# A change to a kernel

A Trainium2 kernel in Tile for eight cores. Each change is traced through the code before it is run; then its result is given, and at the end why.

## The inputs

From the reference program:

~~~python
kernel_name = 'mk_decoder_postln_d1_seqx_r8_6158b8'
~~~

The reference program's inputs, by name, type and shape, before any split over the cores:

~~~text
x: bfloat16 [32, 64, 128]
ctx_1024: bfloat16 [32, 64, 128]
L0_attn_in_proj_w: bfloat16 [384, 128]
L0_attn_in_proj_b: bfloat16 [384]
L0_attn_out_proj_w: bfloat16 [128, 128]
L0_attn_out_proj_b: bfloat16 [128]
L0_xattn_Wq: bfloat16 [128, 128]
L0_xattn_bq: bfloat16 [128]
L0_xattn_Wk: bfloat16 [128, 128]
L0_xattn_bk: bfloat16 [128]
L0_xattn_Wv: bfloat16 [128, 128]
L0_xattn_bv: bfloat16 [128]
L0_xattn_Wo: bfloat16 [128, 128]
L0_xattn_bo: bfloat16 [128]
L0_ffn_sW1: bfloat16 [1, 128, 512]
L0_ffn_sb1: bfloat16 [1, 512]
L0_ffn_sW2: bfloat16 [1, 512, 128]
L0_ffn_sb2: bfloat16 [1, 128]
L0_ffn_rW1: bfloat16 [15, 128, 256]
L0_ffn_rb1: bfloat16 [15, 256]
L0_ffn_rW2: bfloat16 [15, 256, 128]
L0_ffn_rb2: bfloat16 [15, 128]
L0_ffn_gW: bfloat16 [128, 15]
L0_ffn_gb: bfloat16 [15]
~~~

## The kernel

This version passes the check below. Lines that stand in the diff are not repeated here, as marked.

~~~python
from concourse import mybir
import numpy as np
import ml_dtypes
AF = mybir.ActivationFunctionType
ALU = mybir.AluOpType
AX = mybir.AxisListType
BF = mybir.dt.bfloat16
F32 = mybir.dt.float32
EPS = 1e-5
def input_shard_spec():
    ax = ("core_a", "core_b", "hbm")
    return {"x": (None, ax, None), "ctx_1024": (ax, None, None)}
# ... lines 13 to 411 stand in the diff
~~~

## The check

Each version is built for the chip and then run in the instruction-level simulator with its race detector on. The run must end, and the outputs must be finite and agree with the reference within bounds. A version can fail by a data race, a semaphore race, a deadlock, NaN or inf, wrong values, a read of memory that it has not written, or a refusal by the build. The simulator fills memory that was never written with NaN and refuses most reads of bytes that still belong to an earlier tile. Tile gives a tile its slot at its first write; tiles of one tag take their slots in the order in which the code first writes them, while other ready work may be reordered; a deadlock over slots is found when the kernel is built. The race detector takes semaphore waits and drains, with what follows from them, as order. Queue order serves between TensorE's matmuls and transposes, except in the row-tile case below; on another engine it does not order a compute instruction's write after an earlier compute instruction's read, whatever the distance. It also counts as data races, when nothing orders them, two engines on one PSUM bank and 32-partition quadrant, reads included; two matmuls from different row tiles of one tiling mode into one bank and quadrant; and two Pool instructions in which different Q7 cores both read or both write the same 16 partitions, the cores being counted from each operand's start partition. A wait on an engine's compute instruction covers its earlier compute instructions. Most reads of SBUF or PSUM bytes last written under another tensor's name are refused, padding included.

## Change 1, to the kernel above

~~~diff
--- before.py
+++ after.py
@@ -13,399 +13,444 @@
 def _consts():
     p = np.arange(128)
     ident = np.eye(128)
-    negi = -np.eye(128)
     maskq = ((p[:, None] % 32) // 8 == np.arange(4)[None, :]).astype(np.float64)
-    selq = (p[:, None] % 32 == np.arange(32)[None, :]).astype(np.float64)
-    mask2 = (p[:, None] // 32 == np.arange(4)[None, :]).astype(np.float64)
     sel = np.zeros((128, 8, 32))
     for g in range(4):
         for b in range(8):
             sel[32 * g + b, b, :] = -1.0
-    parts = [ident, negi, maskq, selq, mask2, sel.reshape(128, 256), 2.0 * ident]
+    res = np.eye(128)
+    res[0:127, 127] = -1.0
+    res[127, :] = 0.0
+    parts = [ident, maskq, -ident, sel.reshape(128, 256), res, 2.0 * res]
     return np.concatenate(parts, axis=1).astype(ml_dtypes.bfloat16)
 def kernel(tc, ins, outs):
+    with tc.manual_schedule():
+        _body(tc, ins, outs)
+def _body(tc, ins, outs):
     nc = tc.nc
     out = outs[0]
-    MM = nc.tensor.matmul
+    V, A, G, SP = nc.vector, nc.scalar, nc.gpsimd, nc.sync
     def mm(o, l, r, start=True, stop=True, tp=None):
-        return MM(o, lhsT=l, rhs=r, start=start, stop=stop, skip_group_check=True, tile_position=tp)
-    cnp = _consts()
-    cd = nc.inline_tensor(cnp, name="kconsts")
+        return nc.tensor.matmul(o, lhsT=l, rhs=r, start=start, stop=stop, skip_group_check=True, tile_position=tp)
+    T = nc.tensor.transpose
+    cd = nc.inline_tensor(_consts(), name="kconsts")
     with tc.sbuf_pool(name="sb", bufs=1) as pool, tc.psum_pool(name="ps", bufs=1) as pp:
         def sb(name, shape, dt=BF):
             return pool.tile(shape, dt, name=name)
         def ps(name, shape, bank, dt=F32):
             return pp.tile(shape, dt, name=name, offset=2048 * bank)
-        nc.scalar.preload_act_table_set("natural_log_exp_and_others")
         xs = sb("xs", [128, 2, 128])
         xv = ins["x"].rearrange("s (t b) e -> t b s e", t=2)
-        for t in range(2):
-            nc.sync.dma_start(out=xs[:, t, :], in_=xv[t])
-        ct = sb("ct", [128, cnp.shape[1]])
-        nc.scalar.dma_start(out=ct[:], in_=cd[:, :])
+        ct = sb("ct", [128, 516])
         ws = sb("ws", [128, 3, 128])
-        nc.sync.dma_start(out=ws[:], in_=ins["L0_attn_in_proj_w"].rearrange("(k p) i -> p k i", p=128))
         inb = sb("inb", [1, 384])
-        nc.scalar.dma_start(out=inb[:], in_=ins["L0_attn_in_proj_b"][:].unsqueeze(0))
         cs = sb("cs", [128, 2, 128])
-        nc.sync.dma_start(out=cs[:], in_=ins["ctx_1024"].rearrange("n t e -> (n t) e").rearrange("(t p) e -> p t e", p=128))
         wos = sb("wos", [128, 128])
-        nc.sync.dma_start(out=wos[:], in_=ins["L0_attn_out_proj_w"][:, :])
+        wx = sb("wx", [128, 2, 128])
+        NW = 512 + 3840
+        W = sb("W", [128, NW + 144])
+        Wb = sb("Wb", [128, NW + 144])
+        bxt = sb("bxt", [16, 2, 4, 32])
+        wop = sb("wop", [128, 4, 128])
+        res = sb("res", [128, 2, 128])
         ob = sb("ob", [1, 128])
-        nc.gpsimd.dma_start(out=ob[:], in_=ins["L0_attn_out_proj_b"][:].unsqueeze(0))
-        wx = sb("wx", [128, 3, 128])
-        for i, k in enumerate(("q", "k", "v")):
-            nc.sync.dma_start(out=wx[:, i, :], in_=ins["L0_xattn_W" + k][:, :])
-        bxt = sb("bxt", [16, 3, 4, 32])
-        nc.vector.memset(bxt[:], 0.0)
-        for i, k in enumerate(("q", "k", "v")):
+        rb2 = sb("rb2", [15, 128])
+        w2s = sb("w2s", [128, 4, 128])
+        w2r = sb("w2r", [128, 15, 2, 128])
+        A.dma_start(out=ct[:], in_=cd[:, 0:516])
+        for t in range(2):
+            SP.dma_start(out=xs[:, t, :], in_=xv[t])
+        A.dma_start(out=inb[:], in_=ins["L0_attn_in_proj_b"][:].unsqueeze(0))
+        A.preload_act_table_set("natural_log_exp_and_others")
+        SP.dma_start(out=ws[:], in_=ins["L0_attn_in_proj_w"].rearrange("(k p) i -> p k i", p=128))
+        SP.dma_start(out=wos[:], in_=ins["L0_attn_out_proj_w"][:, :])
+        SP.dma_start(out=cs[:], in_=ins["ctx_1024"].rearrange("n t e -> (n t) e").rearrange("(t p) e -> p t e", p=128))
+        for i, k in enumerate(("k", "v")):
+            SP.dma_start(out=wx[:, i, :], in_=ins["L0_xattn_W" + k][:, :])
+        SP.dma_start(out=W[0:127, NW + 16:NW + 144], in_=ins["L0_xattn_Wq"][0:127, :])
+        SP.dma_start(out=Wb[0:127, NW + 16:NW + 144], in_=ins["L0_xattn_Wq"][127:128, :].to_broadcast([127, 128]))
+        SP.dma_start(out=W[0:127, 0:512], in_=ins["L0_ffn_sW1"][0, 0:127, :])
+        SP.dma_start(out=Wb[0:127, 0:512], in_=ins["L0_ffn_sW1"][0, 127:128, :].to_broadcast([127, 512]))
+        for e0, e1 in ((0, 7), (7, 15)):
+            c = slice(512 + 256 * e0, 512 + 256 * e1)
+            n = e1 - e0
+            SP.dma_start(out=W[0:127, c].rearrange("d (e f) -> d e f", e=n),
+                         in_=ins["L0_ffn_rW1"][e0:e1, 0:127, :].rearrange("e d f -> d e f"))
+            SP.dma_start(out=Wb[0:127, c].rearrange("d (e f) -> d e f", e=n),
+                         in_=ins["L0_ffn_rW1"][e0:e1, 127:128, :].rearrange("e d f -> d e f").to_broadcast([127, n, 256]))
+        SP.dma_start(out=w2s[:], in_=ins["L0_ffn_sW2"][0].rearrange("(p k) d -> p k d", k=4))
+        SP.dma_start(out=w2r[:], in_=ins["L0_ffn_rW2"].rearrange("e (p j) d -> p e j d", j=2))
+        ones = sb("ones", [1, 256])
+        V.memset(ones[:], 1.0)
+        epst = sb("epst", [128, 1], F32)
+        V.memset(epst[:], EPS)
+        mhalf = sb("mhalf", [128, 1], F32)
+        V.memset(mhalf[:], -0.5)
+        nm = sb("nm", [128, 4, 32])
+        V.memset(nm[:], 0.0)
+        vX = sb("vX", [128, 2, 4, 4, 9])
+        V.memset(vX[:, :, :, :, 8:9], 1.0)
+        x1n = sb("x1n", [128, 2, 128])
+        V.memset(x1n[:, :, 127:128], 1.0)
+        x2n = [sb(f"x2n{p}", [128, 128]) for p in range(2)]
+        for p in range(2):
+            V.memset(x2n[p][:, 127:128], 1.0)
+        V.memset(bxt[:], 0.0)
+        G.memset(wop[:], 0.0)
+        G.dma_start(out=ob[:], in_=ins["L0_attn_out_proj_b"][:].unsqueeze(0))
+        G.dma_start(out=W[127:128, NW + 16:NW + 144], in_=ins["L0_xattn_bq"][:].unsqueeze(0))
+        for i, k in enumerate(("k", "v")):
             src = ins["L0_xattn_b" + k].rearrange("(c d) -> c d", d=8)
-            nc.gpsimd.dma_start(out=bxt[:, i, :, 0:8], in_=src.unsqueeze(1).to_broadcast([16, 4, 8]))
-        wop = sb("wop", [128, 4, 128])
-        nc.gpsimd.memset(wop[:], 0.0)
+            G.dma_start(out=bxt[:, i, :, 0:8], in_=src.unsqueeze(1).to_broadcast([16, 4, 8]))
+        G.dma_start(out=res[0:127], in_=cd[0:127, 516:772].rearrange("p (a c) -> p a c", a=2))
+        G.dma_start(out=res[127:128, 0, :], in_=ins["L0_xattn_bo"][:].unsqueeze(0))
+        G.dma_start(out=res[127:128, 1, :], in_=ins["L0_ffn_sb2"][:, :])
         wo4 = ins["L0_xattn_Wo"].rearrange("(g c d) e -> g d c e", g=4, c=4)
         for g in range(4):
-            nc.gpsimd.dma_start(out=wop[32 * g:32 * g + 8, :, :], in_=wo4[g])
-        xbo = sb("xbo", [1, 128])
-        nc.gpsimd.dma_start(out=xbo[:], in_=ins["L0_xattn_bo"][:].unsqueeze(0))
-        gw = sb("gw", [128, 15])
-        nc.gpsimd.dma_start(out=gw[:], in_=ins["L0_ffn_gW"][:, :])
-        gb = sb("gb", [1, 15])
-        nc.gpsimd.dma_start(out=gb[:], in_=ins["L0_ffn_gb"][:].unsqueeze(0))
-        sb1 = sb("sb1", [1, 512])
-        nc.gpsimd.dma_start(out=sb1[:], in_=ins["L0_ffn_sb1"][:, :])
-        rb1 = sb("rb1", [1, 15 * 256])
-        nc.gpsimd.dma_start(out=rb1[:], in_=ins["L0_ffn_rb1"].rearrange("e f -> (e f)").unsqueeze(0))
-        sb2 = sb("sb2", [1, 128])
-        nc.gpsimd.dma_start(out=sb2[:], in_=ins["L0_ffn_sb2"][:, :])
-        rb2 = sb("rb2", [15, 128])
-        nc.gpsimd.dma_start(out=rb2[:], in_=ins["L0_ffn_rb2"][:, :])
-        w1s = sb("w1s", [128, 512])
-        nc.sync.dma_start(out=w1s[:], in_=ins["L0_ffn_sW1"][0])
-        w1r = sb("w1r", [128, 15, 256])
-        w2s = sb("w2s", [128, 4, 128])
-        w2r = sb("w2r", [128, 15, 2, 128])
-        nc.sync.dma_start(out=w1r[:], in_=ins["L0_ffn_rW1"].rearrange("e d f -> d e f"))
-        nc.sync.dma_start(out=w2s[:], in_=ins["L0_ffn_sW2"][0].rearrange("(p k) d -> p k d", k=4))
-        nc.sync.dma_start(out=w2r[:], in_=ins["L0_ffn_rW2"].rearrange("e (p j) d -> p e j d", j=2))
+            G.dma_start(out=wop[32 * g:32 * g + 8, :, :], in_=wo4[g])
+        G.dma_start(out=W[0:127, NW:NW + 15], in_=ins["L0_ffn_gW"][0:127, :])
+        G.dma_start(out=Wb[0:127, NW:NW + 15], in_=ins["L0_ffn_gW"][127:128, :].to_broadcast([127, 15]))
+        G.dma_start(out=W[127:128, NW:NW + 15], in_=ins["L0_ffn_gb"][:].unsqueeze(0))
+        G.dma_start(out=W[127:128, 0:512], in_=ins["L0_ffn_sb1"][:, :])
+        G.dma_start(out=W[127:128, 512:NW], in_=ins["L0_ffn_rb1"].rearrange("e f -> (e f)").unsqueeze(0))
+        G.dma_start(out=rb2[:], in_=ins["L0_ffn_rb2"][:, :])
+        def fold(a, b):
+            V.tensor_tensor(W[0:127, a:b], W[0:127, a:b], Wb[0:127, a:b], ALU.subtract)
         ident = ct[:, 0:128]
-        negi = ct[:, 128:256]
-        maskq = ct[:, 256:260]
-        selq = ct[:, 260:292]
-        mask2 = ct[:, 292:296]
-        sel = ct[:, 296:552]
-        ident2 = ct[:, 552:680]
-        ones = sb("ones", [1, 512])
-        nc.vector.memset(ones[:], 1.0)
+        maskq = ct[:, 128:132]
+        negi = ct[:, 132:260]
+        sel = ct[:, 260:516]
         maskf = sb("maskf", [128, 4], F32)
-        nc.vector.tensor_copy(maskf[:], maskq)
-        epst = sb("epst", [128, 1], F32)
-        nc.vector.memset(epst[:], EPS)
-        mhalf = sb("mhalf", [128, 1], F32)
-        nc.vector.memset(mhalf[:], -0.5)
-        pxT = ps("pxT", [128, 256], 4, BF)
-        for t in range(2):
-            nc.tensor.transpose(pxT[:, 128 * t:128 * t + 128], xs[:, t, :], ident)
+        V.tensor_copy(maskf[:], maskq)
         xT = sb("xT", [128, 256])
-        nc.vector.tensor_copy(xT[:], pxT[:])
-        pwT = ps("pwT", [128, 3, 128], 5, BF)
-        for k in range(3):
-            nc.tensor.transpose(pwT[:, k, :], ws[:, k, :], ident)
+        for t in range(2):
+            pxT = ps(f"pxT{t}", [128, 128], 4 if t == 0 else 2, BF)
+            T(pxT[:], xs[:, t, :], ident)
+            V.tensor_copy(xT[:, 128 * t:128 * t + 128], pxT[:])
+        pwT = ps("pwT", [128, 2, 128], 5, BF)
+        pwV = ps("pwV", [128, 128], 3, BF)
+        for k in range(2):
+            T(pwT[:, k, :], ws[:, k, :], ident)
+        T(pwV[:], ws[:, 2, :], ident)
         wT = sb("wT", [128, 3, 128])
-        nc.scalar.copy(wT[:], pwT[:])
+        A.copy(wT[:, 0:2], pwT[:])
+        V.tensor_copy(wT[:, 2], pwV[:])
         pQ = ps("pQ", [128, 256], 6)
-        mm(pQ[:], wT[:, 0, :], xT[:], stop=False)
-        mm(pQ[:], inb[:, 0:128], ones[:, 0:256], start=False)
         pK = ps("pK", [128, 256], 7)
-        mm(pK[:], wT[:, 1, :], xT[:], stop=False)
-        mm(pK[:], inb[:, 128:256], ones[:, 0:256], start=False)
         pV = ps("pV", [128, 2, 128], 4)
+        mm(pQ[:], inb[:, 0:128], ones[:, 0:256], stop=False)
+        mm(pK[:], inb[:, 128:256], ones[:, 0:256], stop=False)
+        mm(pQ[:], wT[:, 0, :], xT[:], start=False)
+        mm(pK[:], wT[:, 1, :], xT[:], start=False)
         for bh in range(2):
-            mm(pV[:, bh, :], xT[:, 128 * bh:128 * bh + 128], wT[:, 2, :], start=(bh == 0), stop=False)
-            mm(pV[:, bh, :], ones[:, 0:128], inb[:, 256:384], start=False)
+            mm(pV[:, bh, :], ones[:, 0:128], inb[:, 256:384], start=(bh == 0), stop=False)
+        for bh in range(2):
+            mm(pV[:, bh, :], xT[:, 128 * bh:128 * bh + 128], wT[:, 2, :], start=False)
         kT = sb("kT", [128, 8, 32])
-        nc.scalar.copy(kT[:].rearrange("p b s -> p (b s)"), pK[:])
         qbd = sb("qbd", [128, 8, 4, 32])
-        nc.vector.tensor_tensor(
-            qbd[:, :, 0:2].rearrange("p b h s -> p h b s"),
-            pQ[:].rearrange("p (b s) -> p b s", b=8).unsqueeze(1).to_broadcast([128, 2, 8, 32]),
-            maskq[:, 0:2].unsqueeze(2).unsqueeze(3).to_broadcast([128, 2, 8, 32]), ALU.mult)
+        pQv = pQ[:].rearrange("p (b s) -> p b s", b=8)
+        V.tensor_tensor(qbd[:, :, 0:2].rearrange("p b h s -> p h b s"), pQv.unsqueeze(1).to_broadcast([128, 2, 8, 32]),
+                        maskq[:, 0:2].unsqueeze(2).unsqueeze(3).to_broadcast([128, 2, 8, 32]), ALU.mult)
         for h in (2, 3):
-            nc.scalar.activation(qbd[:, :, h], pQ[:].rearrange("p (b s) -> p b s", b=8), AF.Copy, scale=maskf[:, h:h + 1])
-        vX = sb("vX", [128, 2, 4, 33])
-        nc.gpsimd.memset(vX[:, :, :, 32:33], 1.0)
-        nc.vector.tensor_copy(vX[:, :, :, 0:32], pV[:].rearrange("p a (h c) -> p a h c", h=4))
-        S1 = ps("S1", [128, 4, 512], 0)
+            A.activation(qbd[:, :, h], pQv, AF.Copy, scale=maskf[:, h:h + 1])
+        A.copy(kT[:].rearrange("p b s -> p (b s)"), pK[:])
+        wop_perm = sb("wosp", [128, 4, 4, 8])
+        G.tensor_copy(wop_perm[:], wos[:].rearrange("o (hq h d) -> o h hq d", hq=4, h=4))
+        pcT = ps("pcT", [128, 256], 3, BF)
+        for t in range(2):
+            T(pcT[:, 128 * t:128 * t + 128], cs[:, t, :], ident)
+        cT = sb("cT", [128, 256])
+        V.tensor_copy(cT[:], pcT[:])
+        V.tensor_copy(vX[:, :, :, :, 0:8], pV[:].rearrange("p a (q h d) -> p a q h d", q=4, h=4))
+        S1a = ps("S1a", [128, 4, 512], 0)
         for hq in range(4):
             r = slice(32 * hq, 32 * hq + 32)
             for b in range(8):
-                mm(S1[:, hq, 32 * b:32 * b + 32], qbd[r, b].rearrange("p h s -> p (h s)"), kT[r, b, :], tp=(32 * hq, 0))
-        nm = sb("nm", [128, 4, 32])
-        nc.gpsimd.memset(nm[:], 0.0)
+                mm(S1a[:, hq, 32 * b:32 * b + 32], qbd[r, b].rearrange("p h s -> p (h s)"), kT[r, b, :], tp=(32 * hq, 0))
+        poW = ps("poW", [128, 128], 5, BF)
+        T(poW[:], wop_perm[:].rearrange("o h q d -> o (h q d)"), ident)
+        owT = sb("owT", [128, 128])
+        A.copy(owT[:], poW[:])
+        S1b = ps("S1b", [128, 4, 512], 4)
+        for hq in range(4):
+            r = slice(32 * hq, 32 * hq + 32)
+            for bh in range(2):
+                for b4 in range(4):
+                    b = 4 * bh + b4
+                    mm(S1b[32 * b4:32 * b4 + 32, hq, 128 * bh:128 * bh + 128], kT[r, b, :],
+                       qbd[r, b].rearrange("p h s -> p (h s)"), start=(bh == 0), stop=False, tp=(32 * hq, 32 * b4))
         for a in range(2):
-            nc.vector.tensor_reduce(
-                nm[:, 2 * a:2 * a + 2, 0:8],
-                S1[:, 2 * a:2 * a + 2, 0:256].rearrange("p q (b k) -> p q b k", k=32), AX.X, ALU.max)
-        pnT = ps("pnT", [128, 128], 5, BF)
-        nc.tensor.transpose(pnT[:], nm[:].rearrange("p q b -> p (q b)"), ident)
+            V.tensor_reduce(nm[:, 2 * a:2 * a + 2, 0:8],
+                            S1a[:, 2 * a:2 * a + 2, 0:256].rearrange("p q (b k) -> p q b k", k=32), AX.X, ALU.max)
+        pnT = ps("pnT", [128, 128], 0, BF)
+        T(pnT[:], nm[:].rearrange("p q b -> p (q b)"), ident)
         nmT = sb("nmT", [128, 128])
-        nc.vector.tensor_copy(nmT[:], pnT[:])
+        V.tensor_copy(nmT[:], pnT[:])
         pT = sb("pT", [128, 4, 256])
         for hq in range(4):
             r = slice(32 * hq, 32 * hq + 32)
             for bh in range(2):
                 for b4 in range(4):
                     b = 4 * bh + b4
-                    mm(S1[32 * b4:32 * b4 + 32, hq, 256 + 128 * bh:384 + 128 * bh], kT[r, b, :],
-                       qbd[r, b].rearrange("p h s -> p (h s)"), start=(bh == 0), stop=False, tp=(32 * hq, 32 * b4))
-            for bh in range(2):
-                for b4 in range(4):
-                    b = 4 * bh + b4
-                    mm(S1[32 * b4:32 * b4 + 32, hq, 256 + 128 * bh:384 + 128 * bh], sel[r, 32 * b:32 * b + 32],
+                    mm(S1b[32 * b4:32 * b4 + 32, hq, 128 * bh:128 * bh + 128], sel[r, 32 * b:32 * b + 32],
                        nmT[r, :], start=False, tp=(32 * hq, 32 * b4))
         for a in range(2):
-            nc.scalar.activation(pT[:, 2 * a:2 * a + 2, :], S1[:, 2 * a:2 * a + 2, 256:512], AF.Exp, scale=8.0 ** -0.5)
-        A1 = ps("A1", [128, 4, 512], 4)
-        for b4 in range(4):
-            r = slice(32 * b4, 32 * b4 + 32)
+            A.activation(pT[:, 2 * a:2 * a + 2, :], S1b[:, 2 * a:2 * a + 2, 0:256], AF.Exp, scale=8.0 ** -0.5)
+        fold(NW + 16, NW + 144)
+        fold(0, 2304)
+        A1 = ps("A1", [128, 4, 512], 0)
+        for hq in range(4):
             for bh in range(2):
-                for hq in range(4):
-                    o = (bh * 4 + hq) * 33
-                    mm(A1[:, b4, o:o + 33], pT[r, hq, 128 * bh:128 * bh + 128], vX[r, bh, hq, :], tp=(32 * b4, 0))
-        Av = A1[:, :, 0:264].rearrange("p b (g c) -> p b g c", c=33)
+                o = (bh * 4 + hq) * 9
+                for h in range(4):
+                    for b4 in range(4):
+                        r = slice(32 * b4, 32 * b4 + 32)
+                        mm(A1[32 * h:32 * h + 32, b4, o:o + 9], pT[r, hq, 128 * bh + 32 * h:128 * bh + 32 * h + 32],
+                           vX[r, bh, hq, h, :], tp=(32 * b4, 32 * h))
+        pY = [ps(f"pY{t}", [128, 128], 4 + t) for t in range(2)]
+        for t in range(2):
+            mm(pY[t][:], xT[:, 128 * t:128 * t + 128], ident, stop=False)
+            mm(pY[t][:], ones[:, 0:128], ob[:], start=False, stop=False)
+        Av = A1[:, :, 0:72].rearrange("p b (t q c) -> p b t q c", t=2, q=4)
         rc = sb("rc", [128, 4, 8], F32)
-        nc.vector.reciprocal(rc[:], Av[:, :, :, 32])
-        rm = sb("rm", [128, 32, 4], F32)
-        nc.vector.tensor_tensor(rm[:], rc[:].rearrange("p b g -> p (b g)").unsqueeze(2).to_broadcast([128, 32, 4]),
-                                mask2.unsqueeze(1).to_broadcast([128, 32, 4]), ALU.mult)
-        om = sb("om", [128, 4, 8, 4, 8])
-        pO = ps("pO", [128, 8, 32], 0)
-        for b4 in range(4):
-            nc.vector.tensor_tensor(om[:, b4], Av[:, b4, :, 0:32].rearrange("p g (h d) -> p g h d", h=4),
-                                    rm[:, 8 * b4:8 * b4 + 8, :].unsqueeze(3).to_broadcast([128, 8, 4, 8]), ALU.mult)
-            for bh in range(2):
-                mm(pO[:, 4 * bh + b4, :], om[:, b4, 4 * bh:4 * bh + 4].rearrange("p g h d -> p (g h d)"), selq,
-                   start=(b4 == 0 and bh == 0))
-        oT = sb("oT", [128, 256])
-        nc.scalar.copy(oT[:], pO[:].rearrange("p b s -> p (b s)"))
-        poW = ps("poW", [128, 128], 3, BF)
-        nc.tensor.transpose(poW[:], wos[:], ident)
-        owT = sb("owT", [128, 128])
-        nc.scalar.copy(owT[:], poW[:])
-        def layernorm(y, T, dst, st_name, on_act=False):
-            st = sb(st_name + "s", [128, T, 6], F32)
-            mv = sb(st_name + "m", [128, T, 2], F32)
-            for t in range(T):
-                nc.vector.bn_stats(st[:, t, :], y[t])
-                nc.vector.bn_aggr(mv[:, t, :], st[:, t, :])
-            rs = sb(st_name + "r", [128, T], F32)
-            if on_act:
-                nc.scalar.activation(rs[:], mv[:, :, 1], AF.Ln, bias=epst[:])
-                nc.scalar.activation(rs[:], rs[:], AF.Exp, scale=-0.5)
-            else:
-                ve = sb(st_name + "v", [128, T], F32)
-                nc.vector.tensor_scalar(ve[:], mv[:, :, 1], EPS, None, ALU.add)
-                nc.gpsimd.tensor_tensor(rs[:], ve[:], mhalf[:].to_broadcast([128, T]), ALU.pow)
-            for t in range(T):
-                nc.vector.tensor_scalar(dst[t], y[t], mv[:, t, 0:1], rs[:, t:t + 1], ALU.subtract, ALU.mult)
-        pY = ps("pY", [128, 2, 128], 1)
-        for t in range(2):
-            mm(pY[:, t, :], xT[:, 128 * t:128 * t + 128], ident, start=(t == 0), stop=False)
-            mm(pY[:, t, :], ones[:, 0:128], ob[:], start=False, stop=False)
-        for t in range(2):
-            mm(pY[:, t, :], oT[:, 128 * t:128 * t + 128], owT[:], start=False)
-        x1n = sb("x1n", [128, 2, 128])
-        layernorm([pY[:, 0, :], pY[:, 1, :]], 2, [x1n[:, 0, :], x1n[:, 1, :]], "l1", on_act=True)
-        px1 = ps("px1", [128, 256], 2, BF)
-        for t in range(2):
-            nc.tensor.transpose(px1[:, 128 * t:128 * t + 128], x1n[:, t, :], ident)
+        V.reciprocal(rc[:], Av[:, :, :, :, 8].rearrange("p b t q -> p b (t q)"))
+        om = sb("om", [128, 2, 4, 4, 8])
+        oT = sb("oT", [128, 2, 128])
+        for t in range(2):
+            V.tensor_tensor(om[:, t], Av[:, :, t, :, 0:8],
+                            rc[:, :, 4 * t:4 * t + 4].unsqueeze(3).to_broadcast([128, 4, 4, 8]), ALU.mult)
+            V.transpose(oT[:, t, :], om[:, t].rearrange("p b q d -> p (b q d)"))
+            mm(pY[t][:], oT[:, t, :], owT[:], start=False)
+        def heads8(pt, wsrc, src, bias=None):
+            if bias is not None:
+                for k in range(2):
+                    mm(pt[:, 8 * k:8 * k + 8, :], bias, ct[0:16, 8 * k:8 * k + 8].unsqueeze(2).to_broadcast([16, 8, 64]), stop=False)
+            for c in range(16):
+                for j in range(4):
+                    mm(pt[32 * j:32 * j + 8, c, :], wsrc[:, 8 * c:8 * c + 8], src(j),
+                       start=(bias is None and c % 8 == 0), tp=(0, 32 * j))
+        cTv = cT[:].rearrange("e (n hh j r) -> e n hh j r", n=4, hh=4, j=4)
+        csrc = lambda j: cTv[:, :, :, j, :].rearrange("e n hh r -> e (n hh) r")
+        pKx = ps("pKx", [128, 16, 64], 0)
+        heads8(pKx, wx[:, 0], csrc, bxt[:, 0].rearrange("c j d -> c (j d)"))
+        st = sb("l1s", [128, 2, 6], F32)
+        mv = sb("l1m", [128, 2, 2], F32)
+        rs = sb("l1r", [128, 2], F32)
+        for t in range(2):
+            V.bn_stats(st[:, t, :], pY[t][:])
+            V.bn_aggr(mv[:, t, :], st[:, t, :])
+            A.activation(rs[:, t:t + 1], mv[:, t, 1:2], AF.Ln, bias=epst[:])
+            A.activation(rs[:, t:t + 1], rs[:, t:t + 1], AF.Exp, scale=-0.5)
         x1s = sb("x1s", [128, 256])
-        nc.vector.tensor_copy(x1s[:].rearrange("p (s b) -> p s b", b=8), px1[:].rearrange("p (b s) -> p s b", b=8))
+        x1sv = x1s[:].rearrange("e (s b) -> e b s", b=8)
+        px1 = [ps(f"px1{t}", [128, 128], 6 + t, BF) for t in range(2)]
+        for t in range(2):
+            V.tensor_scalar(x1n[:, t, 0:127], pY[t][:, 0:127], mv[:, t, 0:1], rs[:, t:t + 1], ALU.subtract, ALU.mult)
+            T(px1[t][:], x1n[:, t, :], ident)
+            cp = A.copy if t == 0 else V.tensor_copy
+            cp(x1sv[:, 4 * t:4 * t + 4, :], px1[t][:].rearrange("e (b s) -> e b s", b=4))
         x1r = sb("x1r", [128, 8, 32])
         with tc.collective(replica_groups=[list(range(8))], shared_outs=[x1r[:]], sems=1) as cc:
             cc.remote_dma_broadcast_einops(x1r[:], x1s[:], remote_sem=cc.sems[0], rearrange="R p (S c) -> S p R c")
             cc.wait_inc(cc.sems[0], 16, acquire=[x1r[:]])
-        pcT = ps("pcT", [128, 256], 3, BF)
-        for t in range(2):
-            nc.tensor.transpose(pcT[:, 128 * t:128 * t + 128], cs[:, t, :], ident)
-        cT = sb("cT", [128, 256])
-        nc.vector.tensor_copy(cT[:], pcT[:])
-        def heads8(i, pt, src):
-            for k in range(2):
-                mm(pt[:, 8 * k:8 * k + 8, :], bxt[:, i].rearrange("c j d -> c (j d)"),
-                   ct[0:16, 8 * k:8 * k + 8].unsqueeze(2).to_broadcast([16, 8, 64]), stop=False)
-            for c in range(16):
-                for j in range(4):
-                    mm(pt[32 * j:32 * j + 8, c, :], wx[:, i, 8 * c:8 * c + 8], src(j), start=False, tp=(0, 32 * j))
-        def evac2(dst, src):
-            d = dst[:].rearrange("p g c r -> p c g r")
-            s = src[:].rearrange("p c (g r) -> p c g r", r=4)
-            nc.scalar.copy(d[:, 0:8], s[:, 0:8])
-            nc.vector.tensor_copy(d[:, 8:16], s[:, 8:16])
-        cTv = cT[:].rearrange("e (n hh j r) -> e n hh j r", n=4, hh=4, j=4)
-        pKx = ps("pKx", [128, 16, 64], 4)
-        heads8(1, pKx, lambda j: cTv[:, :, :, j, :].rearrange("e n hh r -> e (n hh) r"))
+        pVx = ps("pVx", [128, 16, 64], 2)
+        heads8(pVx, wx[:, 1], csrc, bxt[:, 1].rearrange("c j d -> c (j d)"))
+        def pm(t):
+            return t.rearrange("p c (g r) -> p c g r", r=4)
         kx = sb("kx", [128, 16, 16, 4])
-        evac2(kx, pKx)
-        pVx = ps("pVx", [128, 16, 64], 6)
-        heads8(2, pVx, lambda j: cTv[:, :, :, j, :].rearrange("e n hh r -> e (n hh) r"))
         v8 = sb("v8", [128, 16, 16, 4])
-        evac2(v8, pVx)
-        pVT = ps("pVT", [128, 2, 4, 128], 4, BF)
+        qx = sb("qx", [128, 16, 16, 4])
+        A.copy(kx[:].rearrange("p g c r -> p c g r"), pm(pKx[:]))
+        A.copy(v8[:].rearrange("p g c r -> p c g r"), pm(pVx[:]))
+        fold(2304, NW + 15)
+        x1tok = sb("x1tok", [128, 4, 8, 8])
+        G.tensor_copy(x1tok[:], x1r[:].rearrange("e R (n b) -> e n R b", n=4))
+        x1v = x1r[:].rearrange("e (hh jl) (n jh r) -> e hh jl n jh r", jl=2, n=4, jh=2)
+        pQx = ps("pQx", [128, 16, 64], 4)
+        heads8(pQx, W[:, NW + 16:NW + 144], lambda j: x1v[:, :, j // 2, :, j % 2, :].rearrange("e hh n r -> e n hh r"))
+        pVT = ps("pVT", [128, 2, 4, 128], 7, BF)
         for n in range(4):
             p, n2 = n // 2, n % 2
             for hh in range(4):
-                nc.tensor.transpose(pVT[64 * n2:64 * n2 + 64, p, hh, :], v8[:, 4 * n + hh].rearrange("p c r -> p (c r)"), ident)
+                T(pVT[64 * n2:64 * n2 + 64, p, hh, :], v8[:, 4 * n + hh].rearrange("p c r -> p (c r)"), ident)
+        qd = qx[:].rearrange("p g c r -> p c g r")
+        A.copy(qd[:, :, 0:8], pm(pQx[:])[:, :, 0:8])
+        V.tensor_copy(qd[:, :, 8:16], pm(pQx[:])[:, :, 8:16])
         vx = sb("vx", [128, 2, 4, 4, 32])
-        nc.vector.tensor_copy(vx[:].rearrange("p a h j d -> p a h (j d)"), pVT[:])
-        x1v = x1r[:].rearrange("e (hh jl) (n jh r) -> e hh jl n jh r", jl=2, n=4, jh=2)
-        pQx = ps("pQx", [128, 16, 64], 4)
-        heads8(0, pQx, lambda j: x1v[:, :, j // 2, :, j % 2, :].rearrange("e hh n r -> e n hh r"))
-        qx = sb("qx", [128, 16, 16, 4])
-        evac2(qx, pQx)
-        S2 = ps("S2", [128, 4, 2, 4, 64], 0)
+        A.copy(vx[:].rearrange("p a h j d -> p a h (j d)"), pVT[:])
         kxv = kx[:].rearrange("p (n hh) c r -> p n hh (c r)", n=4)
         qxv = qx[:].rearrange("p (n hh) c r -> p n hh (c r)", n=4)
+        S2 = [ps(f"S2{p}", [128, 4, 512], 4 * p) for p in range(2)]
+        S2v = [S2[p][:, :, 0:256].rearrange("p j (h t) -> p j h t", h=4) for p in range(2)]
+        E = [sb(f"E{p}", [128, 4, 4, 64]) for p in range(2)]
+        En = [sb(f"En{p}", [128, 4, 4, 64]) for p in range(2)]
+        mx = sb("mx", [128, 2, 64])
+        lnd = sb("lnd", [128, 2, 64], F32)
+        rcx = sb("rcx", [128, 2, 64])
         for p in range(2):
             for n2 in range(2):
                 n = 2 * p + n2
                 for hh in range(4):
                     for j in range(4):
                         r = slice(32 * j, 32 * j + 8)
-                        mm(S2[64 * n2:64 * n2 + 64, j, p, hh, :], kxv[r, n, hh], qxv[r, n, hh],
-                           start=(p == 0 and hh == 0), stop=False, tp=(32 * j, 64 * n2))
-        mx = sb("mx", [128, 2, 64])
-        E = sb("E", [128, 4, 2, 4, 64])
-        En = sb("En", [128, 4, 2, 4, 64])
-        lnd = sb("lnd", [128, 2, 64], F32)
-        rcx = sb("rcx", [128, 2, 64])
-        for p in range(2):
-            nc.vector.tensor_reduce(mx[:, p, :], S2[:, :, p].rearrange("p j h t -> p t j h"), AX.XY, ALU.max)
+                        mm(S2v[p][64 * n2:64 * n2 + 64, j, hh, :], kxv[r, n, hh], qxv[r, n, hh],
+                           start=(hh == 0), stop=False, tp=(32 * j, 64 * n2))
+        for p in range(2):
+            V.tensor_reduce(mx[:, p, :], S2v[p].rearrange("p j h t -> p t j h"), AX.XY, ALU.max)
             for j in range(4):
-                mm(S2[:, j, p], negi, mx[:, p, :].unsqueeze(1).to_broadcast([128, 4, 64]), start=False)
-            nc.scalar.activation(E[:, :, p].rearrange("p j h t -> p j (h t)"),
-                                 S2[:, :, p].rearrange("p j h t -> p j (h t)"), AF.Exp, scale=128.0 ** -0.5)
-        pD = ps("pD", [128, 2, 64], 4)
-        for p in range(2):
+                mm(S2v[p][:, j], negi, mx[:, p, :].unsqueeze(1).to_broadcast([128, 4, 64]), start=False)
+            A.activation(E[p][:].rearrange("p j h t -> p j (h t)"), S2[p][:, :, 0:256], AF.Exp, scale=128.0 ** -0.5)
+        for p in range(2):
+            pD = ps(f"pD{p}", [128, 64], 4 * p)
             for i in range(16):
-                mm(pD[:, p, :], ident, E[:, i // 4, p, i % 4, :], start=(i == 0), stop=(i == 15))
-            nc.scalar.activation(lnd[:, p, :], pD[:, p, :], AF.Ln)
-            nc.scalar.activation(rcx[:, p, :], lnd[:, p, :], AF.Exp, scale=-1.0)
-            nc.vector.tensor_tensor(En[:, :, p], E[:, :, p],
-                                    rcx[:, p, :].unsqueeze(1).unsqueeze(1).to_broadcast([128, 4, 4, 64]), ALU.mult)
-        A2 = ps("A2", [128, 2, 2, 256], 6)
+                mm(pD[:], ident, E[p][:, i // 4, i % 4, :], start=(i == 0), stop=(i == 15))
+            A.activation(lnd[:, p, :], pD[:], AF.Ln)
+            A.activation(rcx[:, p, :], lnd[:, p, :], AF.Exp, scale=-1.0)
+            V.tensor_tensor(En[p][:], E[p][:], rcx[:, p, :].unsqueeze(1).unsqueeze(1).to_broadcast([128, 4, 4, 64]), ALU.mult)
+        A.preload_act_table_set("gelu_and_others")
         obx = sb("obx", [128, 2, 4, 2, 16, 4])
-        x1tok = sb("x1tok", [128, 4, 8, 8])
-        nc.gpsimd.tensor_copy(x1tok[:], x1r[:].rearrange("e R (n b) -> e n R b", n=4))
-        x2T = []
+        A2 = [ps(f"A2{p}", [128, 2, 512], 4 * p + 1) for p in range(2)]
+        py = [ps(f"py{p}", [128, 128], 4 * p + 3) for p in range(2)]
         for p in range(2):
             for h in range(16):
                 j, hh = h % 4, h // 4
                 for n2 in range(2):
                     r = slice(64 * n2, 64 * n2 + 64)
                     for g in range(4):
-                        mm(A2[32 * g:32 * g + 32, n2, p, 16 * h:16 * h + 16], vx[r, p, hh, j, :],
-                           En[r, j, p, hh, 16 * g:16 * g + 16], tp=(64 * n2, 32 * g))
-            for n2, eng in ((0, nc.scalar.copy), (1, nc.vector.tensor_copy)):
+                        mm(A2[p][32 * g:32 * g + 32, n2, 16 * h:16 * h + 16], vx[r, p, hh, j, :],
+                           En[p][r, j, hh, 16 * g:16 * g + 16], tp=(64 * n2, 32 * g))
+            mm(py[p][:], x1tok[:, 2 * p:2 * p + 2].rearrange("e n R b -> e (n R b)"), res[:, 0, :], stop=False)
+            for n2, eng in ((0, A.copy), (1, V.tensor_copy)):
                 eng(obx[:, p, :, n2].rearrange("q c h r -> q h c r"),
-                    A2[:, n2, p, :].rearrange("q (h c r) -> q h c r", h=16, c=4))
-            py = ps(f"py{p}", [128, 128], 5)
-            mm(py[:], x1tok[:, 2 * p:2 * p + 2].rearrange("e n R b -> e (n R b)"), ident, stop=False)
-            mm(py[:], ones[:, 0:128], xbo[:], start=False, stop=False)
+                    A2[p][:, n2, 0:256].rearrange("q (h c r) -> q h c r", h=16, c=4))
+        mvs = {}
+        def ln_stats(name, y):
+            s_ = sb(name + "s", [128, 6], F32)
+            m_ = sb(name + "m", [128, 2], F32)
+            r_ = sb(name + "r", [128, 1], F32)
+            V.bn_stats(s_[:], y)
+            V.bn_aggr(m_[:], s_[:])
+            G.tensor_scalar(r_[:], m_[:, 1:2], EPS, None, ALU.add)
+            G.tensor_tensor(r_[:], r_[:], mhalf[:], ALU.pow)
+            mvs[name] = (m_, r_)
+        def ln_apply(name, dst, y):
+            m_, r_ = mvs[name]
+            V.tensor_scalar(dst, y, m_[:, 0:1], r_[:], ALU.subtract, ALU.mult)
+        for p in range(2):
             for c in range(4):
-                mm(py[:], obx[:, p, c].rearrange("q n h r -> q (n h r)"), wop[:, c, :], start=False, stop=(c == 3))
-            x2n = sb(f"x2n{p}", [128, 128])
-            layernorm([py[:]], 1, [x2n[:]], f"l2{p}")
-            px2 = ps(f"px2{p}", [128, 128], 4, BF)
-            nc.tensor.transpose(px2[:], x2n[:], ident)
-            x2 = sb(f"x2T{p}", [128, 128])
-            nc.vector.tensor_copy(x2[:], px2[:])
-            x2T.append(x2)
-        every = sb("every", [128, 8, 2, 128])
-        w1sv = w1s[:].rearrange("d (p k) -> d k p", k=4)
-        sb1v = sb1[:].rearrange("o (p k) -> o k p", k=4)
-        w1rv = w1r[:].rearrange("d e (p j) -> d e j p", j=2)
-        rb1v = rb1[:].rearrange("o (e p j) -> o e j p", e=15, j=2)
+                mm(py[p][:], obx[:, p, c].rearrange("q n h r -> q (n h r)"), wop[:, c, :], start=False, stop=(c == 3))
+            ln_stats(f"l2{p}", py[p][:])
+        x2T = [sb(f"x2T{p}", [128, 128]) for p in range(2)]
+        def x2_finish(p):
+            ln_apply(f"l2{p}", x2n[p][:, 0:127], py[p][:, 0:127])
+            px2 = ps(f"px2{p}", [128, 128], 4 * p, BF)
+            T(px2[:], x2n[p][:], ident)
+            V.tensor_copy(x2T[p][:], px2[:])
+        gate = [sb(f"gate{p}", [128, 16], F32) for p in range(2)]
+        gT = [sb(f"gT{p}", [15, 128]) for p in range(2)]
+        def router(p):
+            pl = ps(f"pl{p}", [128, 16], 4)
+            mm(pl[:, 0:15], x2T[p][:], W[:, NW:NW + 15])
+            m8 = sb(f"m8{p}", [128, 8], F32)
+            V.max(m8[:], pl[:, 0:15])
+            nm8 = sb(f"nm8{p}", [128, 1], F32)
+            V.tensor_scalar(nm8[:], m8[:, 0:1], -0.5, None, ALU.mult)
+            msk = sb(f"msk{p}", [128, 15], F32)
+            V.tensor_scalar(msk[:], pl[:, 0:15], m8[:, 2:3], None, ALU.is_ge)
+            th = sb(f"th{p}", [128, 15], F32)
+            A.activation(th[:], pl[:, 0:15], AF.Tanh, bias=nm8[:], scale=0.5)
+            den = sb(f"den{p}", [128, 15], F32)
+            V.tensor_scalar(den[:], th[:], -1.0, 1.0, ALU.mult, ALU.add)
+            V.reciprocal(den[:], den[:])
+            ex = sb(f"ex{p}", [128, 15], F32)
+            V.scalar_tensor_tensor(ex[:], th[:], 1.0, den[:], ALU.add, ALU.mult)
+            sm = sb(f"sm{p}", [128, 1], F32)
+            V.tensor_reduce(sm[:], ex[:], AX.X, ALU.add)
+            V.reciprocal(sm[:], sm[:])
+            V.scalar_tensor_tensor(gate[p][:, 0:15], ex[:], sm[:], msk[:], ALU.mult, ALU.mult)
+            gbf = sb(f"gbf{p}", [128, 15])
+            V.tensor_copy(gbf[:], gate[p][:, 0:15])
+            return gbf
+        def gate_T(p, gbf):
+            pg = ps(f"pg{p}", [128, 128], 4, BF)
+            T(pg[0:15, :], gbf[:], ident)
+            V.tensor_copy(gT[p][:], pg[0:15, :])
+        w1sv = W[:, 0:512].rearrange("d (p k) -> d k p", k=4)
+        w1rv = W[:, 512:NW].rearrange("d (e p j) -> d e j p", e=15, j=2)
         groups = [[("s", k) for k in range(4)] + [("r", e, j) for e in (0, 1) for j in (0, 1)]]
         for e0 in (2, 6, 10, 14):
             groups.append([("r", e, j) for e in range(e0, min(e0 + 4, 15)) for j in (0, 1)])
-        hcount = 0
-        ycount = 0
-        ysend = []
-        for p in range(2):
-            x2 = x2T[p]
-            pl = ps(f"pl{p}", [128, 16], 4)
-            mm(pl[:, 0:15], x2[:], gw[:], stop=False)
-            mm(pl[:, 0:15], ones[:, 0:128], gb[:], start=False)
-            m8 = sb(f"m8{p}", [128, 8], F32)
-            nc.vector.max(m8[:], pl[:, 0:15])
-            nm8 = sb(f"nm8{p}", [128, 1], F32)
-            nc.vector.tensor_scalar(nm8[:], m8[:, 0:1], -0.5, None, ALU.mult)
-            th = sb(f"th{p}", [128, 15], F32)
-            nc.scalar.activation(th[:], pl[:, 0:15], AF.Tanh, bias=nm8[:], scale=0.5)
-            msk = sb(f"msk{p}", [128, 15], F32)
-            nc.vector.tensor_scalar(msk[:], pl[:, 0:15], m8[:, 2:3], None, ALU.is_ge)
-            den = sb(f"den{p}", [128, 15], F32)
-            nc.vector.tensor_scalar(den[:], th[:], -1.0, 1.0, ALU.mult, ALU.add)
-            nc.vector.reciprocal(den[:], den[:])
-            ex = sb(f"ex{p}", [128, 15], F32)
-            nc.vector.scalar_tensor_tensor(ex[:], th[:], 1.0, den[:], ALU.add, ALU.mult)
-            sm = sb(f"sm{p}", [128, 1], F32)
-            nc.vector.tensor_reduce(sm[:], ex[:], AX.X, ALU.add)
-            nc.vector.reciprocal(sm[:], sm[:])
-            gate = sb(f"gate{p}", [128, 16], F32)
-            nc.vector.scalar_tensor_tensor(gate[:, 0:15], ex[:], sm[:], msk[:], ALU.mult, ALU.mult)
-            gbf = sb(f"gbf{p}", [128, 15])
-            nc.vector.tensor_copy(gbf[:], gate[:, 0:15])
-            pg = ps(f"pg{p}", [128, 128], 4, BF)
-            nc.tensor.transpose(pg[0:15, :], gbf[:], ident)
-            gT = sb(f"gT{p}", [15, 128])
-            nc.vector.tensor_copy(gT[:], pg[0:15, :])
-            F = ps(f"F{p}", [128, 128], 5 - p)
-            first = True
-            for gi, grp in enumerate(groups):
-                n = len(grp)
-                H = ps(f"H{p}{gi}", [128, 8, 128], 2 * (hcount % 2))
-                hcount += 1
-                for i, ch in enumerate(grp):
-                    if ch[0] == "s":
-                        w, bb = w1sv[:, ch[1], :], sb1v[:, ch[1], :]
-                    else:
-                        w, bb = w1rv[:, ch[1], ch[2], :], rb1v[:, ch[1], ch[2], :]
-                    mm(H[:, i, :], bb, ones[:, 0:128], start=(i % 4 == 0), stop=False)
-                    mm(H[:, i, :], w, x2[:], start=False)
-                hb = sb(f"hb{p}{gi}", [128, 8, 128])
-                nc.scalar.activation(hb[:, 0:n, :], H[:, 0:n, :], AF.Gelu)
-                exps = []
-                for i, ch in enumerate(grp):
-                    if ch[0] == "s":
-                        mm(F[:], hb[:, i, :], w2s[:, ch[1], :], start=first, stop=False)
-                        first = False
-                    elif ch[2] == 0:
-                        exps.append((ch[1], i))
-                if gi == 0:
-                    mm(F[:], x2[:], ident2, start=False, stop=False)
-                    mm(F[:], ones[:, 0:128], sb2[:], start=False, stop=False)
-                    mm(F[:], gT[:], rb2[:], start=False, stop=False)
-                Y = ps(f"Y{p}{gi}", [128, 4, 128], 6 + ycount % 2)
-                ycount += 1
-                ne = len(exps)
-                for q, (e, i) in enumerate(exps):
-                    mm(Y[:, q, :], hb[:, i, :], w2r[:, e, 0, :], start=(q == 0), stop=False)
-                    mm(Y[:, q, :], hb[:, i + 1, :], w2r[:, e, 1, :], start=False)
-                yg = sb(f"yg{p}{gi}", [128, 4, 128])
-                e0 = exps[0][0]
-                nc.vector.tensor_tensor(yg[:, 0:ne, :], Y[:, 0:ne, :],
-                                        gate[:, e0:e0 + ne].unsqueeze(2).to_broadcast([128, ne, 128]), ALU.mult)
-                for q in range(ne):
-                    mm(F[:], ident, yg[:, q, :], start=False, stop=(gi == len(groups) - 1 and q == ne - 1))
+        NG = len(groups)
+        steps = [(p, g) for p in range(2) for g in range(NG)]
+        hbs, ygs = {}, {}
+        F = [None, None]
+        def up(i):
+            p, g = steps[i]
+            grp = groups[g]
+            H = ps(f"H{i}", [128, 8, 128], 2 * (i % 2))
+            for k, ch in enumerate(grp):
+                w = w1sv[:, ch[1], :] if ch[0] == "s" else w1rv[:, ch[1], ch[2], :]
+                mm(H[:, k, :], w, x2T[p][:], start=(k % 4 == 0))
+            hb = sb(f"hb{i}", [128, 8, 128])
+            A.activation(hb[:, 0:len(grp), :], H[:, 0:len(grp), :], AF.Gelu)
+            hbs[i] = hb
+        def down(i):
+            p, g = steps[i]
+            grp, hb = groups[g], hbs[i]
+            exps = [(ch[1], k) for k, ch in enumerate(grp) if ch[0] == "r" and ch[2] == 0]
+            ne = len(exps)
+            Y = ps(f"Y{i}", [128, 4, 128], 6 + i % 2)
+            for q, (e, k) in enumerate(exps):
+                mm(Y[:, q, :], hb[:, k, :], w2r[:, e, 0, :], start=(q == 0), stop=False)
+                mm(Y[:, q, :], hb[:, k + 1, :], w2r[:, e, 1, :], start=False)
+            if g == 0:
+                F[p] = ps(f"F{p}", [128, 128], 5 - p)
+                mm(F[p][:], x2T[p][:], res[:, 1, :], start=True, stop=False)
+                for k in range(4):
+                    mm(F[p][:], hb[:, k, :], w2s[:, k, :], start=False, stop=False)
+            yg = sb(f"yg{i}", [128, 4, 128])
+            e0 = exps[0][0]
+            V.tensor_tensor(yg[:, 0:ne, :], Y[:, 0:ne, :],
+                            gate[p][:, e0:e0 + ne].unsqueeze(2).to_broadcast([128, ne, 128]), ALU.mult)
+            ygs[i] = (yg, ne)
+        def acc(i):
+            p, g = steps[i]
+            yg, ne = ygs[i]
+            for q in range(ne):
+                mm(F[p][:], ident, yg[:, q, :], start=False)
+            if g == 1:
+                mm(F[p][:], gT[p][:], rb2[:], start=False)
+        every = [sb(f"every{p}", [64, 8, 256]) for p in range(2)]
+        ov = out.rearrange("(R p n) (u two) e -> p (n u) R (two e)", R=8, p=2, two=2)
+        def finish(p):
+            ln_stats(f"l3{p}", F[p][:])
             yo = sb(f"yo{p}", [128, 128])
-            layernorm([F[:]], 1, [yo[:]], f"l3{p}")
-            ysend.append(yo)
-        ov = out.rearrange("(R p n) t e -> p (n t) R e", R=8, p=2)
-        with tc.collective(replica_groups=[list(range(8))], shared_outs=[every[:]], sems=2) as cc:
-            for p in range(2):
-                cc.remote_dma_broadcast_einops(every[:, :, p, :], ysend[p][:], remote_sem=cc.sems[p], repeat="R p f -> S p R f")
-                cc.wait_inc(cc.sems[p], 16, acquire=[every[:, :, p, :]])
-            for p in range(2):
-                nc.sync.dma_start(out=ov[p], in_=every[:, :, p, :])
+            ln_apply(f"l3{p}", yo[:], F[p][:])
+            with tc.collective(replica_groups=[list(range(8))], shared_outs=[every[p][:]], sems=1) as cc:
+                cc.remote_dma_broadcast_einops(every[p][:], yo[:], remote_sem=cc.sems[0], repeat="R (p two) f -> S p R (two f)",
+                                               sizes={"two": 2})
+                cc.wait_inc(cc.sems[0], 16, acquire=[every[p][:]])
+                SP.dma_start(out=ov[p], in_=every[p][:])
+        gb_ = [None, None]
+        x2_finish(0)
+        up(0)
+        up(1)
+        gb_[0] = router(0)
+        x2_finish(1)
+        for i in range(2, len(steps) + 2):
+            if i == 2:
+                gate_T(0, gb_[0])
+            if i == 4:
+                gb_[1] = router(1)
+            if i == 5:
+                gate_T(1, gb_[1])
+            if i < len(steps):
+                up(i)
+            if 0 <= i - 1 < len(steps) and i >= 2:
+                if i == 2:
+                    down(0)
+                down(i - 1)
+            if 0 <= i - 2 < len(steps):
+                acc(i - 2)
+                if steps[i - 2][1] == NG - 1:
+                    finish(steps[i - 2][0])
~~~

### Trace

1. The hunks, in the diff's order.
 - Constants: `negi` moves; `selq` and `mask2` go; `res` and `2.0 * res` appear. Width is 128+4+128+256 = 516, then 256 more, ending at 772.
 - `kernel` now runs `_body` under `tc.manual_schedule()`.
 - Loads: `W`, `Wb` (4352+144 columns), `res`, and `bxt` with two entries (k, v) in place of three; `fold` subtracts `Wb` from `W` on rows 0 to 126.
 - Self-attention: `S1a` in banks 0-3, `S1b` in 4-7, `A1` in 0-3 with 9-column blocks, and a vector-engine block transpose into `oT`.
 - First layernorm: `pY0`/`pY1` in banks 4/5, `x1n` column 127 set to 1, `px1` in 6/7.
 - Cross-attention: `heads8` gains `bias=None`; `pKx` in banks 0-1, `pVx` in 2-3, `pQx` in 4-5, `pVT` in 7; `S2`, `E`, `En`, `pD` and `A2` are split by p.
 - Feed-forward: steps are pipelined by `up`, `down`, `acc` and `finish`; H uses 0-3, Y 6/7, F 5/4.
 - Output: one collective per p, with `every{p}` of [64, 8, 256].

2. Does the folding keep the mathematics? A layernorm row sums to about 0, so x127 = -(x0+...+x126). With column 127 set to 1, x @ W becomes the sum over d<127 of x_d(W_d - W_127), plus the bias held in row 127. `res` has -1 in column 127 for rows 0-126 and a bias in row 127, which rebuilds x127 and adds `bo`; the doubled version gives 2x + `sb2`. This agrees up to bf16 rounding.

3. Are all of `W` and `Wb` written before the folds? The DMAs cover columns 0:512, 512:2304 (e 0-6), 2304:4352 (e 7-14), 4352:4367 (gate) and 4368:4496 (Wq). `fold(NW+16, NW+144)`, `fold(0, 2304)` and `fold(2304, NW+15)` read exactly those ranges. Column 4367 has no writer, and no reader either. Closed.

4. Is the `S1b` accumulation sound? Bank 4+hq is written only by row tile 32hq. `start=(bh == 0)` occurs once for each 32-partition output quadrant b4, before the bh=1 columns. The `sel` products come later with start=False. Two row tiles never share a bank here.

5. `A1` writes `A1[32*h:32*h+32, b4, o:o+9]` with tile (32*b4, 32*h). The bank is b4, so each row tile has its own. h runs over 0..3, so all 128 partitions are written; o takes 0, 9, ..., 63, so columns 0:72 are written, the very range `Av` reads. `om` holds (h,s) by (b,q,d). In 32x32 blocks its transpose puts (h,q,d) on the partitions and (b,s) on the columns, which matches `wop_perm` ordered (h q d). The Trainium skill's VectorE page describes independently transposed 32x32 blocks. Nothing fails there.

6. Banks up to this point: `pV` (4), `poW` (5), `pQ` (6) and `pK` (7) are each read by lines issued before `S1b`; `pnT` follows the last read of `S1a`. `pY0`/`pY1` follow the exponentials over `S1b`. Tile orders these reuses, and program order gives no cycle.

7. `heads8` for k, with a bias: `mm(pt[:, 8*k:8*k+8, :], bias, ...)`. The stationary operand is `bxt[:, 0]` as [16, 4*32], so M = 128 and the product writes all 128 partitions of both banks. At j=0 the later products write only partitions 0-7, at j=3 only 96-103; partitions 8-31 of each quadrant already hold the padded zeros. The `v` call is the same. `A.copy` of the full `pKx` and `pVx` is therefore covered.

8. `heads8` for q: `heads8(pQx, W[:, NW+16:NW+144], ...)` passes no bias, so the block `if bias is not None` is skipped. What then writes `pQx`? Only `mm(pt[32*j:32*j+8, c, :], wsrc[:, 8*c:8*c+8], src(j), ...)`. At c=0, j=0 it writes partitions 0-7, columns 0:64. At c=8, j=2 it writes 64-71, in the second bank. At c=15, j=3 it writes 96-103. The union over 64 products is partitions 32j..32j+7, or 32 of 128. Partitions 8-31, 40-63, 72-95 and 104-127 get no write under `pQx`.

9. Does `start=True` fill the others? The Trainium skill's PSUM page says that first_mm clears only bits, and that the inactive partitions of a written quadrant have untouched data. So no value arrives there.

10. Are those partitions read? The evacuation is `A.copy(qd[:, :, 0:8], pm(pQx[:])[:, :, 0:8])` and `V.tensor_copy(qd[:, :, 8:16], pm(pQx[:])[:, :, 8:16])`. `pQx[:]` takes all 128 partitions, so both instructions read partition 8, for example. The slices 0:8 and 8:16 cut only the g dimension. `S2` later reads just `slice(32*j, 32*j+8)` of `qxv`, but that does not narrow the copies themselves.

11. What do the unwritten bytes hold? In bank 4, `pY0` last wrote bytes 0-511 and `S1b` wrote bytes 512-1023; those belong to earlier tiles. In both banks some bytes may never have been written at all, and would hold the NaN fill. Either way the read is of memory not written under this name, which the check refuses.

12. Later places, briefly. `S2[p]`, `A2[p]` and `py[p]` stay in banks 4p to 4p+3, and the `A2` row tile 64*n2 has its own bank n2. `pl` and `pg` use bank 4 before F1 is first written in `down(5)`, at i=6, after `gate_T(1)` at i=5. H0 (banks 0-1) and H1 (banks 2-3) come after `py0` was read in `x2_finish(0)`. `pg[0:15]` is written and read on the same 15 partitions. No earlier failure appears among these.

13. Forecast. The read in step 10 happens on every schedule, at the query evacuation, before any output exists. A NaN finding or wrong values would need the read to be let through, and `S2` never uses those rows. The version should fail by reading PSUM partitions of `pQx` that the removed bias product used to fill.

Verdict before the run: it reads memory that it has not written, or goes out of bounds (chance of passing: 4 in 100).

### Result

The version read memory that it had not written, or went out of bounds.

~~~text
concourse.bass_interp.WorkerFailure: Worker process crashed during simulation: 1 (exit code 1), 2 (exit code 1), 3 (exit code 1), 4 (exit code 1), 5 (exit code 1), 7 (exit code 1), 8 (exit code 1)
Worker 1 raised RuntimeError: Attempt to read data for psum tensor pQx_641 (id: 20) accessed memory that's potentially conflicting with
- S1b_252 (line 41, id: 11)
- pY0_457 (line 41, id: 14)
- pY1_458 (line 41, 
~~~

## Trying a fix

Steps 8 to 11 found this. `pQx_641` is the read of step 10; `S1b_252`, `pY0_457` and `pY1_458` are the earlier owners of banks 4 and 5; the message is cut after `pY1_458`. A zero third entry of `bxt` supplies the padding without adding `bq` twice.

~~~diff
--- before.py
+++ after.py
@@ -51,5 +51,5 @@
         W = sb("W", [128, NW + 144])
         Wb = sb("Wb", [128, NW + 144])
-        bxt = sb("bxt", [16, 2, 4, 32])
+        bxt = sb("bxt", [16, 3, 4, 32])
         wop = sb("wop", [128, 4, 128])
         res = sb("res", [128, 2, 128])
@@ -268,5 +268,6 @@
         x1v = x1r[:].rearrange("e (hh jl) (n jh r) -> e hh jl n jh r", jl=2, n=4, jh=2)
         pQx = ps("pQx", [128, 16, 64], 4)
-        heads8(pQx, W[:, NW + 16:NW + 144], lambda j: x1v[:, :, j // 2, :, j % 2, :].rearrange("e hh n r -> e n hh r"))
+        heads8(pQx, W[:, NW + 16:NW + 144], lambda j: x1v[:, :, j // 2, :, j % 2, :].rearrange("e hh n r -> e n hh r"),
+               bxt[:, 2].rearrange("c j d -> c (j d)"))
         pVT = ps("pVT", [128, 2, 4, 128], 7, BF)
         for n in range(4):
~~~

Two zero products now write all 128 partitions of both `pQx` banks, and the 64 head products add to them. `V.memset(bxt[:], 0.0)` fills entry 2, which no DMA touches; it costs 256 bytes per partition. The folded bias stays single. What the read hid remains the risk: bf16 rounding in the folded weights, perhaps flipping the router's top three, and the paired-row output collective. Chance of passing: 80 in 100.

The patched version passed the check.

The run confirms that the two zero products close the read of `pQx` and that the later stages, folded weights and per-p output included, pass the check; the patched version was not run on a chip. The patch cures the refused read and writes no explicit wait. It gives up a small part of the change: the query call again issues two products over 16 rows, now of zeros, while `bq` stays folded in row 127 of `W`.

## Why change 1 failed

The deciding rule comes from the check: most reads of SBUF or PSUM bytes last written under another tensor's name are refused, padding included. Before the change, `heads8(0, pQx, ...)` always issued the products with `bxt[:, 0]`, whose 128 columns wrote every partition of both banks, so the full evacuation copies read only bytes of `pQx`.

On a chip the stale rows would be copied into `qx`, but `S2` reads only `slice(32 * j, 32 * j + 8)`, so the result would be unharmed: only the checker objects (not run on a chip).

The trace in hindsight. The forecast was right. Steps 8 to 10 decided it, and they hold. Step 11 names earlier owners for bank 4 only; the message also names `pY1`, which lies in bank 5. The result settles step 11's doubt for the reported read: the bytes were refused as belonging to earlier tiles, not met as NaN. The lines behind steps 2 to 6, on folding, `S1b`, `A1` and the early banks, stand unchanged in the patched version, which passed. No step rested on left-out lines.

To carry over. When a change removes a write that also filled the padding of a tile, such as a bias product, compare the bytes that the remaining writes cover with those that later instructions read.
